# A change to a kernel

A Trainium2 kernel in raw Bass. Each change is traced through the code before it is run; then its result is given, and at the end why.

## The inputs

The reference program's inputs, by name, type and shape:

~~~text
x: float32 [2048, 256]
adj: int32 [2048, 2048]
L0_gnn_in_W: float32 [256, 256]
L0_gnn_in_b: float32 [256]
L0_gnn_out_W: float32 [256, 256]
L0_gnn_out_b: float32 [256]
L0_gnn_r_W: float32 [256, 768]
L0_gnn_r_b: float32 [256]
L0_gnn_z_W: float32 [256, 768]
L0_gnn_z_b: float32 [256]
L0_gnn_h_W: float32 [256, 768]
L0_gnn_h_b: float32 [256]
L0_gnn_o1_W: float32 [256, 256]
L0_gnn_o1_b: float32 [256]
L0_gnn_o2_W: float32 [256, 256]
L0_gnn_o2_b: float32 [256]
L1_gnn_w_self: float32 [256, 256]
L1_gnn_w_neigh: float32 [256, 256]
~~~

## The kernel

This version passes the check below. Parts that the changes do not touch are left out, as marked.

~~~python
from contextlib import ExitStack
import concourse.bass as bass
from concourse import mybir
ALU = mybir.AluOpType
ACT = mybir.ActivationFunctionType
AX = mybir.AxisListType
F32 = mybir.dt.float32
F16 = mybir.dt.float16
I32 = mybir.dt.int32
P = 128
N = 2048
D = 256
STEPS = 5
TILES = N // P
CHUNK = 512
CHUNKS = N // CHUNK
PER_CHUNK = CHUNK // P
FT = D // P
KT = 3 * FT
UNITS = 3 * FT
R, Z, H = 0, 1, 2
HI, LO = 0, 1
EPS = 1e-5
STATE_SCALE = 2.0 ** 11
EXP_MASK = 0x7F800000
MANT = 2.0 ** 23
RSQRT_GUESS = 0x5F3759DF
def gnn_kernel(nc, x, adj, in_W, in_b, out_W, out_b, r_W, r_b, z_W, z_b, h_W, h_b,
               o1_W, o1_b, o2_W, o2_b, w_self, w_neigh, out):
    ctx = ExitStack()
    with ctx:
        ctx.enter_context(nc.allow_non_contiguous_dma(reason="biases as columns, 256 numbers each"))
        def sb(name, shape, dt):
            return ctx.enter_context(nc.sbuf_tensor(name, shape, dt))
        def sem(name):
            return ctx.enter_context(nc.semaphore(name))
        A16 = sb("A16", [P, TILES, N], F16)
        AT16 = sb("AT16", [P, TILES, TILES, P], F16)
        state_n = sb("state_n", [P, 2, TILES, D], F16)
        state_t = sb("state_t", [P, FT, N], F32)
# ... lines 41 to 43 left out
        work = sb("work", [P, 18 * 512], F16)
# ... lines 45 to 47 left out
        rowmax = sb("rowmax", [P, UNITS], F32)
        sigma = sb("sigma", [P, UNITS], F32)
# ... lines 50 to 52 left out
        o1b = sb("o1b", [P, FT], F32)
        deg_col = sb("deg_col", [P, TILES], F32)
        stats = sb("stats", [P, PER_CHUNK, 6], F32)
        mv = sb("mv", [P, TILES, 2], F32)
        half_v = sb("half_v", [P, TILES], F32)
        rstd = sb("rstd", [P, TILES], F32)
# ... lines 59 to 64 left out
        s_col = sb("s_col", [P, TILES], F32)
# ... lines 66 to 73 left out
        DB = D + 1
# ... lines 75 to 77 left out
        late = A16[:, :, :].rearrange("p a n -> p (a n)").bitcast(F32)
        xr = late[:, 0:4096].rearrange("p (t d) -> p t d", d=D)
        x1 = late[:, 4096:8192].rearrange("p (t d) -> p t d", d=D)
        h2 = late[:, 8192:12288].rearrange("p (t d) -> p t d", d=D)
        head_n = late[:, 12288:14336].rearrange("p (w g d) -> p w g d", w=4, g=FT)
        head_t = late[:, 14336:15872].rearrange("p (w k d) -> p w k d", w=3, k=FT)
        o2b_all = late[:, 15872:16128]
        wsum_all = late[:, 16128:16384]
        neigh_t = work[:, 0:1024].bitcast(F32).rearrange("p (k d) -> p k d", k=FT)
        ones32 = work[:, 1024:1280].bitcast(F32)
        th = state_n[:, :, :, :].rearrange("p h t d -> p (h t d)").bitcast(F32).rearrange("p (g n) -> p g n", g=FT)
        h2t = state_t
        psum = ctx.enter_context(nc.psum_tensor("psum", [P, 8, CHUNK], F32))
        bank = [psum[:, i, :] for i in range(8)]
        x_loaded = [sem(f"x_loaded{c}") for c in range(CHUNKS)]
# ... lines 93 to 124 left out
        uv_used = sem("uv_used")
# ... lines 126 to 133 left out
        state_new = sem("state_new")
# ... lines 135 to 139 left out
        head_loaded = sem("head_loaded")
        ones_ready = sem("ones_ready")
        xb_ready = sem("xb_ready")
        head_turned = sem("head_turned")
        head_ready = sem("head_ready")
        wsum_summed = sem("wsum_summed")
        wsum_ready = sem("wsum_ready")
        th_summed = sem("th_summed")
        th_ready = sem("th_ready")
        o2_summed = sem("o2_summed")
        o2_taken = sem("o2_taken")
        h2_ready = sem("h2_ready")
        h2_turned = sem("h2_turned")
        h2t_ready = sem("h2t_ready")
        h2col_ready = sem("h2col_ready")
        s_summed = sem("s_summed")
        s_ready = sem("s_ready")
        self_summed = sem("self_summed")
        self_parked = sem("self_parked")
        self_added = sem("self_added")
        out_ready = sem("out_ready")
        stored = sem("stored")
        N_WEIGHT_DMAS = 3 + 2 + 2
        DEG_SPLIT = 1152
        def chunk_of(c):
            return slice(c * CHUNK, (c + 1) * CHUNK)
        def adj_moving(g, jt, c):
            if g < FT:
                return AT16[:, PER_CHUNK * c:PER_CHUNK * (c + 1), jt, :]
            return A16[:, jt, chunk_of(c)]
        def uv_slot(c, g):
            return c % 2 if g == 0 else g + 1
        GROUPS = [(Z, 0, 4), (Z, 1, 5), (R, 0, 6), (R, 1, 7), (H, 0, 4), (H, 1, 5)]
        G = len(GROUPS)
        UV = 2 * FT
        TH_BANKS = [(0, 1), (2, 3)]
        OUT_BANKS = [6, 7, 4, 5]
        TURNS = [(0, 1), (2, 3), (0, 1), (6, 7)]
        DEG_BANKS = [6, 7, 6, 7, 4, 5, 6, 7]
        X_SLOT = [0, 0, 1, 1]
        X_BANKS = [0, 6, 2, 0]
        TURN_AT, COMBINE_AT, SCALE_AT, BACK_AT, LOW_AT = 1, 2, 3, 4, 5
        def unit_at(slot, stage):
            return [slot - stage] if 0 <= slot - stage < UNITS else []
        DEG_SLOTS = {9: 0, 10: 1, 13: 2}
        PRODUCTS = {s: [(2, range(s - 1, s))] for s in range(4, TILES)}
# ... lines 186 to 189 left out
        CAST_IN = {s: [s + 1] for s in range(5)}
        CAST_IN[5] = [6, 7]
        CAST_IN.update({s: [s + 2] for s in range(6, TILES - 2)})
        PRODUCTS_LEFT = [(1, range(8, TILES)), (2, [TILES - 1]), (3, range(8, TILES))]
# ... lines 194 to 232 left out
        def _(pool):
            nc.gpsimd.memset(ident[:, :], 0.0).then_inc(ident_zeroed, 1)
            nc.gpsimd.memset(ones16[:, :], 1.0)
            pool.wait_ge(ident_zeroed, 1)
            nc.gpsimd.affine_select(out=ident[:, :], in_=ident[:, :], compare_op=ALU.not_equal, fill=1.0,
                                    base=0, pattern=[[-1, P]], channel_multiplier=1).then_inc(ident_ready, 1)
            pool.wait_ge(ident_ready, 1)
            nc.gpsimd.tensor_copy(ident16[:, :], ident[:, :]).then_inc(ident16_ready, 1)
            left = slice(0, DEG_SPLIT)
            nc.gpsimd.memset(deg_out[:, left], 0.0).then_inc(deg_added, 1)
            for it in range(TILES):
                for c in range(CHUNKS):
                    if X_SLOT[c] == it:
                        pool.wait_ge(h0_ready, c + 1)
                        rows = slice(4 * c, 4 * c + 4)
                        nc.gpsimd.tensor_scalar(state_n[:, HI, rows, :], xs[:, rows, :], STATE_SCALE, None,
                                                ALU.mult).then_inc(h0_hi, 1)
                pool.wait_ge(adj_cast, it + 1)
                pool.wait_ge(deg_added, it + 1)
                nc.gpsimd.tensor_tensor(deg_out[:, left], deg_out[:, left], A16[:, it, left],
                                        ALU.add).then_inc(deg_added, 1)
            pool.wait_ge(uv_summed, STEPS * CHUNKS * UV)
            pool.wait_ge(uv_used, STEPS * CHUNKS)
            nc.gpsimd.memset(ones32, 1.0).then_inc(ones_ready, 1)
            pool.wait_ge(head_loaded, 16 * 5)
            pool.wait_ge(xr_loaded, 16 * CHUNKS)
            for t in range(TILES):
                nc.gpsimd.tensor_tensor(xr[:, t, :], xr[:, t, :], o2b_all, ALU.add).then_inc(xb_ready, 1)
        @block.scalar
        def _(act):
# ... lines 263 to 313 left out
            def split_uv(t, c, g):
                act.wait_ge(uv_summed, t * (CHUNKS * UV) + UV * c + g + 1)
                user = c - 1 if g == 0 else c
                if user >= 1:
                    act.wait_ge(uv_used, t * CHUNKS + user)
                nc.scalar.activation(uv[:, uv_slot(c, g), HI, :], bank[g], ACT.Copy,
                                     scale=u_scale[:, 0:1]).then_inc(uv_hi, 1)
            def split_nodes(t, c):
                for j, b in enumerate(TURNS[c]):
                    act.wait_ge(turned, t * (2 * CHUNKS) + 2 * c + j + 1)
                    nc.scalar.activation(state_n[:, HI, 4 * c + 2 * j:4 * c + 2 * j + 2, :],
                                         bank[b].rearrange("p (t d) -> p t d", d=D), ACT.Copy,
                                         scale=STATE_SCALE).then_inc(node_hi, 1)
            def switch_on(t, c, n):
                q, m, b = GROUPS[n]
                u = FT * q + m
                act.wait_ge(gate_biased, t * (CHUNKS * G) + G * c + n + 1)
                dst = zt[:, m, :] if q == Z else bank[b]
                nc.scalar.activation(dst, bank[b], ACT.Tanh if q == H else ACT.Sigmoid,
                                     bias=gate_b[:, u:u + 1], scale=inv[:, u:u + 1]).then_inc(gate_on, 1)
            def split_rs(t, c):
                act.wait_ge(gate_summed, t * (CHUNKS * G) + G * c + 4)
                for f in range(FT):
                    act.wait_ge(rs_ready, t * (CHUNKS * FT) + FT * c + f + 1)
                    nc.scalar.activation(ss[:, HI, f, :], bank[6 + f], ACT.Copy,
                                         scale=k_scale[:, 0:1]).then_inc(rs_hi, 1)
            def turned_heads():
                for w in range(4):
                    act.wait_ge(head_turned, w + 1)
                    if w == 3:
                        act.wait_ge(uv_used, STEPS * CHUNKS)
                    dst = head_t[:, w, :, :] if w < 3 else neigh_t
                    nc.scalar.activation(dst, bank[w].rearrange("p (k d) -> p k d", k=FT),
                                         ACT.Copy).then_inc(head_ready, 1)
            def hidden_on(c):
                for g in range(FT):
                    act.wait_ge(th_summed, FT * c + g + 1)
                    nc.scalar.activation(th[:, g, chunk_of(c)], bank[TH_BANKS[c % 2][g]], ACT.Tanh,
                                         bias=o1b[:, g:g + 1]).then_inc(th_ready, 1)
            def step(t, final):
                for c in range(CHUNKS):
                    last = c == CHUNKS - 1
                    if not last:
                        split_uv(t, c + 1, 0)
                    for n in range(4):
                        switch_on(t, c, n)
                        if last and n < 3 and not final:
                            split_nodes(t, n)
                    split_rs(t, c)
                    if not last:
                        split_uv(t, c + 1, 1)
                    elif final:
                        turned_heads()
                        hidden_on(0)
                    switch_on(t, c, 4)
                    switch_on(t, c, 5)
                    if not last:
                        split_state(t, c + 1)
                        split_uv(t, c + 1, 2)
                        split_uv(t, c + 1, 3)
                if not final:
                    split_state(t + 1, 0)
                    split_nodes(t, CHUNKS - 1)
                    for g in range(UV):
                        split_uv(t + 1, 0, g)
# ... lines 379 to 384 left out
            with act.Fori(0, STEPS - 1) as t:
                step(t, False)
            step(STEPS - 1, True)
            for c in range(1, CHUNKS):
                hidden_on(c)
            act.wait_ge(wsum_summed, 1)
            nc.scalar.activation(wsum_all, bank[3][:, 0:D], ACT.Copy).then_inc(wsum_ready, 1)
            for c in range(CHUNKS):
                for f in range(FT):
                    act.wait_ge(h2_turned, FT * c + f + 1)
                    nc.scalar.activation(h2t[:, f, chunk_of(c)], bank[(FT * c + f) % 3],
                                         ACT.Copy).then_inc(h2t_ready, 1)
                if c == 1:
                    act.wait_ge(h2col_ready, 1)
                    for b in range(2):
                        act.wait_ge(self_summed, b + 1)
                        nc.scalar.activation(h2[:, 2 * b:2 * b + 2, :],
                                             bank[OUT_BANKS[b]].rearrange("p (t d) -> p t d", d=D),
                                             ACT.Copy).then_inc(self_parked, 1)
        @block.vector
        def _(dve):
            chain = [0]
            def link(ins):
                chain[0] += 1
                ins.then_inc(dve_chain, 1)
                dve.wait_ge(dve_chain, chain[0])
            def inverse_root(sl):
                link(nc.vector.tensor_scalar(tmp[:, sl], mv[:, sl, 1], EPS, None, ALU.add))
                link(nc.vector.tensor_scalar(half_v[:, sl], tmp[:, sl], -0.5, None, ALU.mult))
                link(nc.vector.tensor_scalar(rstd[:, sl].bitcast(I32), tmp[:, sl].bitcast(I32), 1, None,
                                             ALU.logical_shift_right))
                link(nc.vector.tensor_scalar(rstd[:, sl].bitcast(I32), rstd[:, sl].bitcast(I32), -1.0,
                                             float(RSQRT_GUESS), ALU.mult, ALU.add))
                for _ in range(3):
                    link(nc.vector.tensor_tensor(tmp[:, sl], rstd[:, sl], rstd[:, sl], ALU.mult))
                    link(nc.vector.tensor_tensor(tmp[:, sl], tmp[:, sl], half_v[:, sl], ALU.mult))
                    link(nc.vector.scalar_tensor_tensor(rstd[:, sl], tmp[:, sl], 1.5, rstd[:, sl],
                                                        ALU.add, ALU.mult))
            def power_of_two(dst, src, exponent):
                link(nc.vector.tensor_scalar(dst.bitcast(I32), src.bitcast(I32), EXP_MASK, None, ALU.bitwise_and))
                link(nc.vector.tensor_scalar(dst.bitcast(I32), dst.bitcast(I32), -1.0, (exponent + 254) * MANT,
                                             ALU.mult, ALU.add))
# ... lines 427 to 505 left out
            for s in range(2):
                link(nc.vector.tensor_tensor(c_gate[:, :, s], c_gate[:, :, s], sigma[:, :], ALU.mult))
            nc.vector.reciprocal(inv[:, :], sigma[:, :]).then_inc(scales_ready, 1)
            LINKS = CHUNKS * (G + 2 * FT)
            links = [0]
            def step_link(t, ins):
                links[0] += 1
                ins.then_inc(step_chain, 1)
                dve.wait_ge(step_chain, t * LINKS + links[0])
            def split_state(t, c):
# ... lines 516 to 520 left out
            def split_uv(t, c, g):
                dve.wait_ge(uv_hi, t * (CHUNKS * UV) + UV * c + g + 1)
                slot = uv_slot(c, g)
                nc.vector.scalar_tensor_tensor(uv[:, slot, LO, :], bank[g], u_scale[:, 0:1],
                                               uv[:, slot, HI, :], ALU.mult, ALU.subtract).then_inc(uv_split, 1)
            def split_nodes(t, c):
                for j, b in enumerate(TURNS[c]):
                    dve.wait_ge(node_hi, t * (2 * CHUNKS) + 2 * c + j + 1)
                    rows = slice(4 * c + 2 * j, 4 * c + 2 * j + 2)
                    nc.vector.scalar_tensor_tensor(state_n[:, LO, rows, :],
                                                   bank[b].rearrange("p (t d) -> p t d", d=D),
                                                   STATE_SCALE, state_n[:, HI, rows, :],
                                                   ALU.mult, ALU.subtract).then_inc(node_split, 1)
            def add_degrees(t, c, n):
                q, m, b = GROUPS[n]
                u = FT * q + m
                dve.wait_ge(gate_summed, t * (CHUNKS * G) + G * c + n + 1)
                step_link(t, nc.vector.scalar_tensor_tensor(bank[b], deg_in[:, chunk_of(c)],
                                                            c_gate[:, u, 0:1], bank[b], ALU.mult, ALU.add))
                nc.vector.scalar_tensor_tensor(bank[b], deg_out[:, chunk_of(c)], c_gate[:, u, 1:2],
                                               bank[b], ALU.mult, ALU.add).then_inc(gate_biased, 1)
            def reset_state(t, c, f):
                dve.wait_ge(gate_on, t * (CHUNKS * G) + G * c + 2 + f + 1)
                nc.vector.tensor_tensor(bank[6 + f], bank[6 + f], state_t[:, f, chunk_of(c)],
                                        ALU.mult).then_inc(rs_ready, 1)
            def split_rs(t, c):
                for f in range(FT):
                    dve.wait_ge(rs_hi, t * (CHUNKS * FT) + FT * c + f + 1)
                    nc.vector.scalar_tensor_tensor(ss[:, LO, f, :], bank[6 + f], k_scale[:, 0:1],
                                                   ss[:, HI, f, :], ALU.mult, ALU.subtract).then_inc(rs_split, 1)
            def update(t, c, f):
                dve.wait_ge(gate_on, t * (CHUNKS * G) + G * c + 4 + f + 1)
                h = bank[4 + f]
                st = state_t[:, f, chunk_of(c)]
                step_link(t, nc.vector.tensor_tensor(h, h, st, ALU.subtract))
                step_link(t, nc.vector.tensor_tensor(h, h, zt[:, f, :], ALU.mult))
                nc.vector.tensor_tensor(st, h, st, ALU.add).then_inc(state_new, 1)
            def step(t, final):
                links[0] = 0
                for c in range(CHUNKS):
                    last = c == CHUNKS - 1
                    if not last:
                        split_uv(t, c + 1, 0)
                    for n in range(4):
                        add_degrees(t, c, n)
                        if n >= 2:
                            reset_state(t, c, n - 2)
                        if last and n < 3 and not final:
                            split_nodes(t, n)
                    split_rs(t, c)
                    if not last:
                        split_uv(t, c + 1, 1)
                    add_degrees(t, c, 4)
                    add_degrees(t, c, 5)
                    update(t, c, 0)
                    update(t, c, 1)
                    if not last:
                        split_state(t, c + 1)
                        split_uv(t, c + 1, 2)
                        split_uv(t, c + 1, 3)
                if not final:
                    split_state(t + 1, 0)
                    split_nodes(t, CHUNKS - 1)
                    for g in range(UV):
                        split_uv(t + 1, 0, g)
# ... lines 586 to 589 left out
            with dve.Fori(0, STEPS - 1) as t:
                step(t, False)
            step(STEPS - 1, True)
            dve.wait_ge(head_loaded, 16 * 5)
            for c in range(CHUNKS):
                for j in range(2):
                    dve.wait_ge(xb_ready, 4 * c + 2 * j + 2)
                    dve.wait_ge(o2_summed, 2 * c + j + 1)
                    rows = slice(4 * c + 2 * j, 4 * c + 2 * j + 2)
                    link(nc.vector.tensor_tensor(x1[:, rows, :],
                                                 bank[OUT_BANKS[(2 * c + j) % 4]].rearrange("p (t d) -> p t d", d=D),
                                                 xr[:, rows, :], ALU.add))
                    nc.vector.engine_nop().then_inc(o2_taken, 1)
                for j in range(4):
                    ins = nc.vector.bn_stats(stats[:, j, :], x1[:, 4 * c + j, :])
                link(ins)
                for j in range(4):
                    ins = nc.vector.bn_aggr(mv[:, 4 * c + j, :], stats[:, j, :])
                link(ins)
                sl = slice(4 * c, 4 * c + 4)
                inverse_root(sl)
                for j in range(4 * c, 4 * c + 4):
                    ins = nc.vector.tensor_scalar(h2[:, j, :], x1[:, j, :], mv[:, j, 0:1], rstd[:, j:j + 1],
                                                  ALU.subtract, ALU.mult)
                link(ins)
                nc.vector.tensor_scalar(h2[:, sl, :], h2[:, sl, :], 0.0, None, ALU.max).then_inc(h2_ready, 1)
                dve.wait_ge(h2_ready, c + 1)
                link(nc.vector.tensor_scalar(h2col[:, sl, 0], h2[:, sl, 0], STATE_SCALE, None, ALU.mult))
                nc.vector.scalar_tensor_tensor(h2col[:, sl, 1], h2[:, sl, 0], STATE_SCALE, h2col[:, sl, 0],
                                               ALU.mult, ALU.subtract).then_inc(h2col_ready, 1)
            dve.wait_ge(s_summed, 1)
            link(nc.vector.tensor_reduce(s_col[:, :], bank[3][:, 0:2 * TILES].rearrange("p (t s) -> p t s", s=2),
                                         AX.X, ALU.add))
            link(nc.vector.tensor_scalar(deg_col[:, :], deg_col[:, :], 0.0, 1.0 / STATE_SCALE, ALU.is_gt, ALU.mult))
            link(nc.vector.tensor_tensor(s_col[:, :], s_col[:, :], deg_col[:, :], ALU.mult))
            dve.wait_ge(wsum_ready, 1)
            flat = "p t d -> p (t d)"
            for b in range(2 * CHUNKS):
                if b < 2:
                    dve.wait_ge(self_parked, b + 1)
                    own = h2[:, 2 * b:2 * b + 2, :]
                else:
                    dve.wait_ge(self_summed, b + 1)
                    own = bank[OUT_BANKS[b % 4]].rearrange("p (t d) -> p t d", d=D)
                for i in range(2):
                    n = 2 * b + i
                    ins = nc.vector.scalar_tensor_tensor(h2[:, n, :], wsum_all, s_col[:, n:n + 1], own[:, i, :],
                                                         ALU.mult, ALU.add)
                link(ins)
                if b >= 2:
                    nc.vector.engine_nop().then_inc(self_added, 1)
                rows = slice(2 * b, 2 * b + 2)
                nc.vector.scalar_tensor_tensor(x1[:, rows, :].rearrange(flat), h2[:, rows, :].rearrange(flat), 0.0,
                                               x1[:, rows, :].rearrange(flat), ALU.max, ALU.add).then_inc(out_ready, 1)
        @block.tensor
        def _(pe):
# ... lines 646 to 731 left out
            def whole_group(t, c, g):
                pe.wait_ge(uv_split, t * (CHUNKS * UV) + UV * (c - 1) + g + 1)
                sum_group(c, g, range(TILES))
# ... lines 735 to 771 left out
            def turn_heads():
                pe.wait_ge(uv_split, STEPS * CHUNKS * UV)
                pe.wait_ge(head_loaded, 16 * 5)
                for w in range(4):
                    for k in range(FT):
                        for g in range(FT):
                            last = nc.tensor.transpose(bank[w][:, k * D + g * P:k * D + (g + 1) * P],
                                                       head_n[:, w, g, k * P:(k + 1) * P], ident[:, :])
                    last.then_inc(head_turned, 1)
            def first_layer_hidden(c):
                pe.wait_ge(head_ready, 2 if c == 0 else 4)
                pe.wait_ge(state_new, STEPS * CHUNKS * FT + FT * (c + 1))
                if c >= 2:
                    pe.wait_ge(th_ready, FT * (c - 1))
                for g, b in enumerate(TH_BANKS[c % 2]):
                    for k in range(FT):
                        last = mm(bank[b], head_t[:, 0, k, g * P:(g + 1) * P],
                                  state_t[:, k, chunk_of(c)], start=(k == 0), stop=(k == FT - 1))
                    last.then_inc(th_summed, 1)
            def step(t, final):
                for c in range(CHUNKS):
                    last_chunk = c == CHUNKS - 1
                    if not last_chunk:
                        whole_group(t, c + 1, 0)
                    for n in range(4):
                        gates_rz(t, c, n)
                        if last_chunk and n < 3 and not final:
                            if n == 0:
                                pe.wait_ge(uv_split, t * (CHUNKS * UV) + UV * c + 2)
                            elif n == 1:
                                pe.wait_ge(uv_split, t * (CHUNKS * UV) + UV * c + 4)
                            else:
                                pe.wait_ge(node_split, (t + 1) * (2 * CHUNKS) + 2)
                            turn(t, n)
                    if last_chunk and final:
                        turn_heads()
                    gates_h_uv(t, c)
                    if not last_chunk:
                        whole_group(t, c + 1, 1)
                    elif final:
                        first_layer_hidden(0)
                    gates_h_rs(t, c)
                    if not last_chunk:
                        whole_group(t, c + 1, 2)
                        whole_group(t, c + 1, 3)
                if not final:
                    pe.wait_ge(node_split, (t + 1) * (2 * CHUNKS) + 2 * (CHUNKS - 1))
                    for g in range(UV):
                        if g == UV - 1:
                            turn(t, CHUNKS - 1)
                        sum_group(0, g, range(0, TILES - 4))
                    pe.wait_ge(node_split, (t + 2) * (2 * CHUNKS))
                    for g in range(UV):
                        sum_group(0, g, range(TILES - 4, TILES))
            with pe.Fori(0, STEPS - 1) as t:
                step(t, False)
            step(STEPS - 1, True)
            def first_layer_out(c):
                pe.wait_ge(th_ready, FT * (c + 1))
                for j in range(2):
                    b = 2 * c + j
                    if b == 2:
                        pe.wait_ge(state_new, (STEPS + 1) * (CHUNKS * FT))
                    if b >= 4:
                        pe.wait_ge(o2_taken, b - 3)
                    for i in range(2):
                        n = 2 * b + i
                        for k in range(FT):
                            last = mm(bank[OUT_BANKS[b % 4]][:, i * D:(i + 1) * D], th[:, k, n * P:(n + 1) * P],
                                      head_t[:, 1, k, :], start=(k == 0), stop=(k == FT - 1))
                    last.then_inc(o2_summed, 1)
            def turn_h2(c):
                pe.wait_ge(h2_ready, c + 1)
                for f in range(FT):
                    b = FT * c + f
                    if b >= 3:
                        pe.wait_ge(h2t_ready, b - 2)
                    for j in range(4):
                        last = nc.tensor.transpose(bank[b % 3][:, j * P:(j + 1) * P],
                                                   h2[:, 4 * c + j, f * P:(f + 1) * P], ident[:, :])
                    last.then_inc(h2_turned, 1)
            def sum_neighbours(c):
                pe.wait_ge(h2col_ready, c + 1)
                for jt in range(4 * c, 4 * c + 4):
                    for it in range(TILES):
                        last = mm(bank[3][:, 2 * it:2 * it + 2], AT16[:, it, jt, :], h2col[:, jt, :],
                                  start=(jt == 0 and it == 0), stop=(jt == TILES - 1), skip_group_check=True)
                if c == CHUNKS - 1:
                    last.then_inc(s_summed, 1)
            def own_term(c):
                pe.wait_ge(h2t_ready, FT * (c + 1))
                for j in range(2):
                    b = 2 * c + j
                    if b < 4:
                        pe.wait_ge(o2_taken, 4 + b + 1)
                    elif b < 6:
                        pe.wait_ge(self_parked, b - 3)
                    else:
                        pe.wait_ge(self_added, b - 5)
                    for i in range(2):
                        n = 2 * b + i
                        for k in range(FT):
                            last = mm(bank[OUT_BANKS[b % 4]][:, i * D:(i + 1) * D], h2t[:, k, n * P:(n + 1) * P],
                                      head_t[:, 2, k, :], start=(k == 0), stop=(k == FT - 1))
                    last.then_inc(self_summed, 1)
            first_layer_hidden(1)
            first_layer_out(0)
            first_layer_hidden(2)
            first_layer_out(1)
            first_layer_hidden(3)
            first_layer_out(2)
            pe.wait_ge(th_ready, FT * CHUNKS)
            pe.wait_ge(ones_ready, 1)
            for k in range(FT):
                last = mm(bank[3][:, 0:D], ones32, neigh_t[:, k, :], start=(k == 0), stop=(k == FT - 1))
# ... lines 887 to 900 left out
_INS = ['x', 'adj', 'L0_gnn_in_W', 'L0_gnn_in_b', 'L0_gnn_out_W', 'L0_gnn_out_b', 'L0_gnn_r_W', 'L0_gnn_r_b',
        'L0_gnn_z_W', 'L0_gnn_z_b', 'L0_gnn_h_W', 'L0_gnn_h_b', 'L0_gnn_o1_W', 'L0_gnn_o1_b', 'L0_gnn_o2_W',
        'L0_gnn_o2_b', 'L1_gnn_w_self', 'L1_gnn_w_neigh']
def kernel(**inputs):
# ... lines 905 to 909 left out
    for name in _INS:
        a = np.ascontiguousarray(inputs[name])
        arrays[name + "_dram"] = a
        args.append(nc.dram_tensor(name + "_dram", a.shape, mybir.dt.from_np(a.dtype), kind="ExternalInput").ap())
    out = nc.dram_tensor("out_dram", (N, D), F32, kind="ExternalOutput").ap()
# ... lines 915 to 918 left out
~~~

## The check

Each version is built for the chip and then run in the instruction-level simulator with its race detector on. The run must end, and the outputs must be finite and agree with the reference within bounds. A version can fail by a data race, a semaphore race, a deadlock, NaN or inf, wrong values, a read of memory that it has not written, or a refusal by the build. The simulator fills memory that was never written with NaN and refuses most reads of bytes that still belong to an earlier tile. The race detector takes semaphore waits and drains, with what follows from them, as order. Queue order serves between TensorE's matmuls and transposes, except in the row-tile case below; on another engine it does not order a compute instruction's write after an earlier compute instruction's read, whatever the distance. It also counts as data races, when nothing orders them, two engines on one PSUM bank and 32-partition quadrant, reads included; two matmuls from different row tiles of one tiling mode into one bank and quadrant; and two Pool instructions in which different Q7 cores both read or both write the same 16 partitions, the cores being counted from each operand's start partition. A wait on an engine's compute instruction covers its earlier compute instructions. Most reads of SBUF or PSUM bytes last written under another tensor's name are refused, padding included.

## Change 1, to the kernel above

~~~diff
--- before.py
+++ after.py
@@ -22,6 +22,7 @@
 HI, LO = 0, 1
 EPS = 1e-5
 STATE_SCALE = 2.0 ** 11
+TH_SCALE = 2.0 ** 15
 EXP_MASK = 0x7F800000
 MANT = 2.0 ** 23
 RSQRT_GUESS = 0x5F3759DF
@@ -80,13 +81,20 @@
         x1 = late[:, 4096:8192].rearrange("p (t d) -> p t d", d=D)
         h2 = late[:, 8192:12288].rearrange("p (t d) -> p t d", d=D)
         head_n = late[:, 12288:14336].rearrange("p (w g d) -> p w g d", w=4, g=FT)
-        head_t = late[:, 14336:15872].rearrange("p (w k d) -> p w k d", w=3, k=FT)
+        head_t = A16[:, :, :].rearrange("p a n -> p (a n)")[:, 2 * 14336:2 * 15872].rearrange(
+            "p (h w k d) -> p h w k d", h=2, w=3, k=FT)
         o2b_all = late[:, 15872:16128]
         wsum_all = late[:, 16128:16384]
-        neigh_t = work[:, 0:1024].bitcast(F32).rearrange("p (k d) -> p k d", k=FT)
-        ones32 = work[:, 1024:1280].bitcast(F32)
-        th = state_n[:, :, :, :].rearrange("p h t d -> p (h t d)").bitcast(F32).rearrange("p (g n) -> p g n", g=FT)
-        h2t = state_t
+        fin = A16[:, :, :].rearrange("p a n -> p (a n)")[:, 2 * 8192:2 * 12288].rearrange(
+            "p (c h f n) -> p c h f n", c=CHUNKS, h=2, f=FT)
+        neigh_t = work[:, 1024:2048].bitcast(F32).rearrange("p (k d) -> p k d", k=FT)
+        ones32 = work[:, 0:256].bitcast(F32)
+        th = state_n[:, :, :, :].rearrange("p h t d -> p (h t d)").rearrange("p (h g n) -> p h g n", h=2, g=FT)
+        h2t = state_t[:, :, :].rearrange("p f n -> p (f n)").bitcast(F16).rearrange("p (h f n) -> p h f n", h=2, f=FT)
+        head_max = rowmax[:, 0:3]
+        head_scale = sigma[:, 0:3]
+        head_inv = sigma[:, 3:6]
+        shift = half_v
         psum = ctx.enter_context(nc.psum_tensor("psum", [P, 8, CHUNK], F32))
         bank = [psum[:, i, :] for i in range(8)]
         x_loaded = [sem(f"x_loaded{c}") for c in range(CHUNKS)]
@@ -140,8 +148,20 @@
         head_loaded = sem("head_loaded")
         ones_ready = sem("ones_ready")
         xb_ready = sem("xb_ready")
+        head_maxed = sem("head_maxed")
+        head_max_summed = sem("head_max_summed")
+        head_scaled = sem("head_scaled")
         head_turned = sem("head_turned")
-        head_ready = sem("head_ready")
+        head_hi = sem("head_hi")
+        head_split = sem("head_split")
+        neigh_ready = sem("neigh_ready")
+        final_hi = sem("final_hi")
+        final_split = sem("final_split")
+        th_hi = sem("th_hi")
+        th_split = sem("th_split")
+        norm_ready = sem("norm_ready")
+        h2t_hi = sem("h2t_hi")
+        h2t_split = sem("h2t_split")
         wsum_summed = sem("wsum_summed")
         wsum_ready = sem("wsum_ready")
         th_summed = sem("th_summed")
@@ -150,13 +170,11 @@
         o2_taken = sem("o2_taken")
         h2_ready = sem("h2_ready")
         h2_turned = sem("h2_turned")
-        h2t_ready = sem("h2t_ready")
         h2col_ready = sem("h2col_ready")
         s_summed = sem("s_summed")
         s_ready = sem("s_ready")
         self_summed = sem("self_summed")
         self_parked = sem("self_parked")
-        self_added = sem("self_added")
         out_ready = sem("out_ready")
         stored = sem("stored")
         N_WEIGHT_DMAS = 3 + 2 + 2
@@ -174,6 +192,7 @@
         UV = 2 * FT
         TH_BANKS = [(0, 1), (2, 3)]
         OUT_BANKS = [6, 7, 4, 5]
+        H2_BANKS = [(0, 1), (2, 4), (5, 0), (1, 2)]
         TURNS = [(0, 1), (2, 3), (0, 1), (6, 7)]
         DEG_BANKS = [6, 7, 6, 7, 4, 5, 6, 7]
         X_SLOT = [0, 0, 1, 1]
@@ -252,7 +271,7 @@
                 nc.gpsimd.tensor_tensor(deg_out[:, left], deg_out[:, left], A16[:, it, left],
                                         ALU.add).then_inc(deg_added, 1)
             pool.wait_ge(uv_summed, STEPS * CHUNKS * UV)
-            pool.wait_ge(uv_used, STEPS * CHUNKS)
+            pool.wait_ge(uv_used, STEPS * CHUNKS - 1)
             nc.gpsimd.memset(ones32, 1.0).then_inc(ones_ready, 1)
             pool.wait_ge(head_loaded, 16 * 5)
             pool.wait_ge(xr_loaded, 16 * CHUNKS)
@@ -337,19 +356,29 @@
                     act.wait_ge(rs_ready, t * (CHUNKS * FT) + FT * c + f + 1)
                     nc.scalar.activation(ss[:, HI, f, :], bank[6 + f], ACT.Copy,
                                          scale=k_scale[:, 0:1]).then_inc(rs_hi, 1)
+            def split_final(c):
+                act.wait_ge(state_new, STEPS * CHUNKS * FT + FT * (c + 1))
+                nc.scalar.activation(fin[:, c, HI, :, :], state_t[:, :, chunk_of(c)], ACT.Copy,
+                                     scale=STATE_SCALE).then_inc(final_hi, 1)
             def turned_heads():
-                for w in range(4):
+                act.wait_ge(head_scaled, 1)
+                for w in range(3):
                     act.wait_ge(head_turned, w + 1)
-                    if w == 3:
-                        act.wait_ge(uv_used, STEPS * CHUNKS)
-                    dst = head_t[:, w, :, :] if w < 3 else neigh_t
-                    nc.scalar.activation(dst, bank[w].rearrange("p (k d) -> p k d", k=FT),
-                                         ACT.Copy).then_inc(head_ready, 1)
+                    nc.scalar.activation(head_t[:, HI, w, :, :], bank[w].rearrange("p (k d) -> p k d", k=FT),
+                                         ACT.Copy, scale=head_scale[:, w:w + 1]).then_inc(head_hi, 1)
+                act.wait_ge(head_turned, 4)
+                act.wait_ge(uv_used, STEPS * CHUNKS)
+                nc.scalar.activation(neigh_t, bank[3].rearrange("p (k d) -> p k d", k=FT),
+                                     ACT.Copy).then_inc(neigh_ready, 1)
             def hidden_on(c):
-                for g in range(FT):
+                for g, b in enumerate(TH_BANKS[c % 2]):
                     act.wait_ge(th_summed, FT * c + g + 1)
-                    nc.scalar.activation(th[:, g, chunk_of(c)], bank[TH_BANKS[c % 2][g]], ACT.Tanh,
-                                         bias=o1b[:, g:g + 1]).then_inc(th_ready, 1)
+                    nc.scalar.activation(bank[b], bank[b], ACT.Tanh, bias=o1b[:, g:g + 1],
+                                         scale=head_inv[:, 0:1]).then_inc(th_ready, 1)
+                for g, b in enumerate(TH_BANKS[c % 2]):
+                    act.wait_ge(th_ready, FT * c + g + 1)
+                    nc.scalar.activation(th[:, HI, g, chunk_of(c)], bank[b], ACT.Copy,
+                                         scale=TH_SCALE).then_inc(th_hi, 1)
             def step(t, final):
                 for c in range(CHUNKS):
                     last = c == CHUNKS - 1
@@ -357,8 +386,8 @@
                         split_uv(t, c + 1, 0)
                     for n in range(4):
                         switch_on(t, c, n)
-                        if last and n < 3 and not final:
-                            split_nodes(t, n)
+                        if last and n < 3:
+                            split_final(n) if final else split_nodes(t, n)
                     split_rs(t, c)
                     if not last:
                         split_uv(t, c + 1, 1)
@@ -385,22 +414,40 @@
             with act.Fori(0, STEPS - 1) as t:
                 step(t, False)
             step(STEPS - 1, True)
+            split_final(CHUNKS - 1)
             for c in range(1, CHUNKS):
                 hidden_on(c)
             act.wait_ge(wsum_summed, 1)
             nc.scalar.activation(wsum_all, bank[3][:, 0:D], ACT.Copy).then_inc(wsum_ready, 1)
-            for c in range(CHUNKS):
-                for f in range(FT):
+            def normalise(c):
+                act.wait_ge(norm_ready, c // 2 + 1)
+                for j in range(4 * c, 4 * c + 4):
+                    ins = nc.scalar.activation(h2[:, j, :], x1[:, j, :], ACT.Relu, bias=shift[:, j:j + 1],
+                                               scale=rstd[:, j:j + 1])
+                ins.then_inc(h2_ready, 1)
+            def turned_h2(c):
+                for f, b in enumerate(H2_BANKS[c]):
                     act.wait_ge(h2_turned, FT * c + f + 1)
-                    nc.scalar.activation(h2t[:, f, chunk_of(c)], bank[(FT * c + f) % 3],
-                                         ACT.Copy).then_inc(h2t_ready, 1)
-                if c == 1:
-                    act.wait_ge(h2col_ready, 1)
-                    for b in range(2):
-                        act.wait_ge(self_summed, b + 1)
-                        nc.scalar.activation(h2[:, 2 * b:2 * b + 2, :],
-                                             bank[OUT_BANKS[b]].rearrange("p (t d) -> p t d", d=D),
-                                             ACT.Copy).then_inc(self_parked, 1)
+                    nc.scalar.activation(h2t[:, HI, f, chunk_of(c)], bank[b], ACT.Copy,
+                                         scale=STATE_SCALE).then_inc(h2t_hi, 1)
+            def park(c):
+                act.wait_ge(h2col_ready, c + 1)
+                for b in range(2 * c, 2 * c + 2):
+                    act.wait_ge(self_summed, b + 1)
+                    nc.scalar.activation(h2[:, 2 * b:2 * b + 2, :],
+                                         bank[OUT_BANKS[b % 4]].rearrange("p (t d) -> p t d", d=D),
+                                         ACT.Copy, scale=head_inv[:, 2:3]).then_inc(self_parked, 1)
+            normalise(0)
+            normalise(1)
+            turned_h2(0)
+            turned_h2(1)
+            normalise(2)
+            normalise(3)
+            park(0)
+            turned_h2(2)
+            turned_h2(3)
+            for c in range(1, CHUNKS):
+                park(c)
         @block.vector
         def _(dve):
             chain = [0]
@@ -506,6 +553,35 @@
             for s in range(2):
                 link(nc.vector.tensor_tensor(c_gate[:, :, s], c_gate[:, :, s], sigma[:, :], ALU.mult))
             nc.vector.reciprocal(inv[:, :], sigma[:, :]).then_inc(scales_ready, 1)
+            def split_final(c):
+                dve.wait_ge(final_hi, c + 1)
+                nc.vector.scalar_tensor_tensor(fin[:, c, LO, :, :], state_t[:, :, chunk_of(c)], STATE_SCALE,
+                                               fin[:, c, HI, :, :], ALU.mult, ALU.subtract).then_inc(final_split, 1)
+            def max_heads():
+                dve.wait_ge(head_loaded, 16 * 5)
+                nc.vector.tensor_reduce(head_max, head_n[:, 0:3, :, :].rearrange("p w g d -> p w (g d)"), AX.X,
+                                        ALU.max, apply_absolute_value=True).then_inc(head_maxed, 1)
+            def scale_heads():
+                dve.wait_ge(head_max_summed, 1)
+                link(nc.vector.tensor_scalar(head_max, bank[3][:, 0:3], 2.0 ** -100, None, ALU.max))
+                power_of_two(head_scale, head_max, 14)
+                link(nc.vector.reciprocal(head_inv, head_scale))
+                nc.vector.tensor_scalar(head_inv[:, 1:2], head_inv[:, 1:2], 1.0 / TH_SCALE, None, ALU.mult)
+                nc.vector.tensor_scalar(head_inv[:, 2:3], head_inv[:, 2:3], 1.0 / STATE_SCALE, None, ALU.mult)
+                nc.vector.tensor_scalar(head_inv[:, 0:1], head_inv[:, 0:1], 1.0 / STATE_SCALE, None,
+                                        ALU.mult).then_inc(head_scaled, 1)
+            def split_heads():
+                for w in range(3):
+                    dve.wait_ge(head_hi, w + 1)
+                    nc.vector.scalar_tensor_tensor(head_t[:, LO, w, :, :], bank[w].rearrange("p (k d) -> p k d", k=FT),
+                                                   head_scale[:, w:w + 1], head_t[:, HI, w, :, :],
+                                                   ALU.mult, ALU.subtract).then_inc(head_split, 1)
+            def split_hidden(c):
+                for g, b in enumerate(TH_BANKS[c % 2]):
+                    dve.wait_ge(th_hi, FT * c + g + 1)
+                    nc.vector.scalar_tensor_tensor(th[:, LO, g, chunk_of(c)], bank[b], TH_SCALE,
+                                                   th[:, HI, g, chunk_of(c)],
+                                                   ALU.mult, ALU.subtract).then_inc(th_split, 1)
             LINKS = CHUNKS * (G + 2 * FT)
             links = [0]
             def step_link(t, ins):
@@ -565,11 +641,17 @@
                         add_degrees(t, c, n)
                         if n >= 2:
                             reset_state(t, c, n - 2)
-                        if last and n < 3 and not final:
-                            split_nodes(t, n)
+                        if last and n < 3:
+                            split_final(n) if final else split_nodes(t, n)
+                        if last and n == 2 and final:
+                            max_heads()
                     split_rs(t, c)
                     if not last:
                         split_uv(t, c + 1, 1)
+                    elif final:
+                        scale_heads()
+                        split_heads()
+                        split_hidden(0)
                     add_degrees(t, c, 4)
                     add_degrees(t, c, 5)
                     update(t, c, 0)
@@ -590,33 +672,58 @@
             with dve.Fori(0, STEPS - 1) as t:
                 step(t, False)
             step(STEPS - 1, True)
-            dve.wait_ge(head_loaded, 16 * 5)
-            for c in range(CHUNKS):
+            def first_layer(c):
                 for j in range(2):
-                    dve.wait_ge(xb_ready, 4 * c + 2 * j + 2)
-                    dve.wait_ge(o2_summed, 2 * c + j + 1)
-                    rows = slice(4 * c + 2 * j, 4 * c + 2 * j + 2)
-                    link(nc.vector.tensor_tensor(x1[:, rows, :],
-                                                 bank[OUT_BANKS[(2 * c + j) % 4]].rearrange("p (t d) -> p t d", d=D),
-                                                 xr[:, rows, :], ALU.add))
-                    nc.vector.engine_nop().then_inc(o2_taken, 1)
+                    b = 2 * c + j
+                    dve.wait_ge(xb_ready, 2 * b + 2)
+                    dve.wait_ge(o2_summed, b + 1)
+                    rows = slice(2 * b, 2 * b + 2)
+                    ins = nc.vector.scalar_tensor_tensor(x1[:, rows, :],
+                                                         bank[OUT_BANKS[b % 4]].rearrange("p (t d) -> p t d", d=D),
+                                                         head_inv[:, 1:2], xr[:, rows, :], ALU.mult, ALU.add)
+                    ins.then_inc(o2_taken, 1)
+                dve.wait_ge(o2_taken, 2 * c + 2)
                 for j in range(4):
                     ins = nc.vector.bn_stats(stats[:, j, :], x1[:, 4 * c + j, :])
                 link(ins)
                 for j in range(4):
                     ins = nc.vector.bn_aggr(mv[:, 4 * c + j, :], stats[:, j, :])
                 link(ins)
+            def norms(pair):
+                sl = slice(8 * pair, 8 * pair + 8)
+                inverse_root(sl)
+                nc.vector.scalar_tensor_tensor(shift[:, sl], mv[:, sl, 0], -1.0, rstd[:, sl],
+                                               ALU.mult, ALU.mult).then_inc(norm_ready, 1)
+            def split_column(c):
                 sl = slice(4 * c, 4 * c + 4)
-                inverse_root(sl)
-                for j in range(4 * c, 4 * c + 4):
-                    ins = nc.vector.tensor_scalar(h2[:, j, :], x1[:, j, :], mv[:, j, 0:1], rstd[:, j:j + 1],
-                                                  ALU.subtract, ALU.mult)
-                link(ins)
-                nc.vector.tensor_scalar(h2[:, sl, :], h2[:, sl, :], 0.0, None, ALU.max).then_inc(h2_ready, 1)
                 dve.wait_ge(h2_ready, c + 1)
                 link(nc.vector.tensor_scalar(h2col[:, sl, 0], h2[:, sl, 0], STATE_SCALE, None, ALU.mult))
                 nc.vector.scalar_tensor_tensor(h2col[:, sl, 1], h2[:, sl, 0], STATE_SCALE, h2col[:, sl, 0],
                                                ALU.mult, ALU.subtract).then_inc(h2col_ready, 1)
+            def split_h2(c):
+                for f, b in enumerate(H2_BANKS[c]):
+                    dve.wait_ge(h2t_hi, FT * c + f + 1)
+                    nc.vector.scalar_tensor_tensor(h2t[:, LO, f, chunk_of(c)], bank[b], STATE_SCALE,
+                                                   h2t[:, HI, f, chunk_of(c)],
+                                                   ALU.mult, ALU.subtract).then_inc(h2t_split, 1)
+            split_final(CHUNKS - 1)
+            split_hidden(1)
+            first_layer(0)
+            split_hidden(2)
+            first_layer(1)
+            split_hidden(3)
+            norms(0)
+            split_column(0)
+            split_column(1)
+            first_layer(2)
+            first_layer(3)
+            norms(1)
+            split_h2(0)
+            split_h2(1)
+            split_column(2)
+            split_column(3)
+            split_h2(2)
+            split_h2(3)
             dve.wait_ge(s_summed, 1)
             link(nc.vector.tensor_reduce(s_col[:, :], bank[3][:, 0:2 * TILES].rearrange("p (t s) -> p t s", s=2),
                                          AX.X, ALU.add))
@@ -625,19 +732,11 @@
             dve.wait_ge(wsum_ready, 1)
             flat = "p t d -> p (t d)"
             for b in range(2 * CHUNKS):
-                if b < 2:
-                    dve.wait_ge(self_parked, b + 1)
-                    own = h2[:, 2 * b:2 * b + 2, :]
-                else:
-                    dve.wait_ge(self_summed, b + 1)
-                    own = bank[OUT_BANKS[b % 4]].rearrange("p (t d) -> p t d", d=D)
-                for i in range(2):
-                    n = 2 * b + i
-                    ins = nc.vector.scalar_tensor_tensor(h2[:, n, :], wsum_all, s_col[:, n:n + 1], own[:, i, :],
+                dve.wait_ge(self_parked, b + 1)
+                for n in (2 * b, 2 * b + 1):
+                    ins = nc.vector.scalar_tensor_tensor(h2[:, n, :], wsum_all, s_col[:, n:n + 1], h2[:, n, :],
                                                          ALU.mult, ALU.add)
                 link(ins)
-                if b >= 2:
-                    nc.vector.engine_nop().then_inc(self_added, 1)
                 rows = slice(2 * b, 2 * b + 2)
                 nc.vector.scalar_tensor_tensor(x1[:, rows, :].rearrange(flat), h2[:, rows, :].rearrange(flat), 0.0,
                                                x1[:, rows, :].rearrange(flat), ALU.max, ALU.add).then_inc(out_ready, 1)
@@ -772,21 +871,34 @@
             def turn_heads():
                 pe.wait_ge(uv_split, STEPS * CHUNKS * UV)
                 pe.wait_ge(head_loaded, 16 * 5)
+                pe.wait_ge(head_maxed, 1)
+                pe.wait_ge(ones_ready, 1)
+                mm(bank[3][:, 0:3], ones32, head_max, start=True, stop=True).then_inc(head_max_summed, 1)
                 for w in range(4):
+                    if w == 3:
+                        pe.wait_ge(head_scaled, 1)
                     for k in range(FT):
                         for g in range(FT):
                             last = nc.tensor.transpose(bank[w][:, k * D + g * P:k * D + (g + 1) * P],
                                                        head_n[:, w, g, k * P:(k + 1) * P], ident[:, :])
                     last.then_inc(head_turned, 1)
+            def three_passes(dst, w, k, x):
+                for j, (wp, xp) in enumerate(((HI, HI), (HI, LO), (LO, HI))):
+                    last = mm(dst, x[xp], head_t[:, wp, w, k, :],
+                              start=(k == 0 and j == 0), stop=(k == FT - 1 and j == 2))
+                return last
             def first_layer_hidden(c):
-                pe.wait_ge(head_ready, 2 if c == 0 else 4)
-                pe.wait_ge(state_new, STEPS * CHUNKS * FT + FT * (c + 1))
+                pe.wait_ge(head_split, 2 if c == 0 else 3)
+                if c == 1:
+                    pe.wait_ge(neigh_ready, 1)
+                pe.wait_ge(final_split, c + 1)
                 if c >= 2:
-                    pe.wait_ge(th_ready, FT * (c - 1))
+                    pe.wait_ge(th_split, FT * (c - 1))
                 for g, b in enumerate(TH_BANKS[c % 2]):
                     for k in range(FT):
-                        last = mm(bank[b], head_t[:, 0, k, g * P:(g + 1) * P],
-                                  state_t[:, k, chunk_of(c)], start=(k == 0), stop=(k == FT - 1))
+                        for j, (wp, xp) in enumerate(((HI, HI), (LO, HI), (HI, LO))):
+                            last = mm(bank[b], head_t[:, wp, 0, k, g * P:(g + 1) * P], fin[:, c, xp, k, :],
+                                      start=(k == 0 and j == 0), stop=(k == FT - 1 and j == 2))
                     last.then_inc(th_summed, 1)
             def step(t, final):
                 for c in range(CHUNKS):
@@ -827,7 +939,7 @@
                 step(t, False)
             step(STEPS - 1, True)
             def first_layer_out(c):
-                pe.wait_ge(th_ready, FT * (c + 1))
+                pe.wait_ge(th_split, FT * (c + 1))
                 for j in range(2):
                     b = 2 * c + j
                     if b == 2:
@@ -837,17 +949,18 @@
                     for i in range(2):
                         n = 2 * b + i
                         for k in range(FT):
-                            last = mm(bank[OUT_BANKS[b % 4]][:, i * D:(i + 1) * D], th[:, k, n * P:(n + 1) * P],
-                                      head_t[:, 1, k, :], start=(k == 0), stop=(k == FT - 1))
+                            last = three_passes(bank[OUT_BANKS[b % 4]][:, i * D:(i + 1) * D], 1, k,
+                                                [th[:, h, k, n * P:(n + 1) * P] for h in (HI, LO)])
                     last.then_inc(o2_summed, 1)
             def turn_h2(c):
                 pe.wait_ge(h2_ready, c + 1)
-                for f in range(FT):
-                    b = FT * c + f
-                    if b >= 3:
-                        pe.wait_ge(h2t_ready, b - 2)
+                for f, b in enumerate(H2_BANKS[c]):
+                    if b in OUT_BANKS:
+                        pe.wait_ge(o2_taken, OUT_BANKS.index(b) + 5)
+                    elif c >= 2:
+                        pe.wait_ge(h2t_split, c)
                     for j in range(4):
-                        last = nc.tensor.transpose(bank[b % 3][:, j * P:(j + 1) * P],
+                        last = nc.tensor.transpose(bank[b][:, j * P:(j + 1) * P],
                                                    h2[:, 4 * c + j, f * P:(f + 1) * P], ident[:, :])
                     last.then_inc(h2_turned, 1)
             def sum_neighbours(c):
@@ -859,20 +972,20 @@
                 if c == CHUNKS - 1:
                     last.then_inc(s_summed, 1)
             def own_term(c):
-                pe.wait_ge(h2t_ready, FT * (c + 1))
+                pe.wait_ge(h2t_split, FT * (c + 1))
+                if c == 1:
+                    pe.wait_ge(h2t_split, 5)
                 for j in range(2):
                     b = 2 * c + j
                     if b < 4:
                         pe.wait_ge(o2_taken, 4 + b + 1)
-                    elif b < 6:
+                    else:
                         pe.wait_ge(self_parked, b - 3)
-                    else:
-                        pe.wait_ge(self_added, b - 5)
                     for i in range(2):
                         n = 2 * b + i
                         for k in range(FT):
-                            last = mm(bank[OUT_BANKS[b % 4]][:, i * D:(i + 1) * D], h2t[:, k, n * P:(n + 1) * P],
-                                      head_t[:, 2, k, :], start=(k == 0), stop=(k == FT - 1))
+                            last = three_passes(bank[OUT_BANKS[b % 4]][:, i * D:(i + 1) * D], 2, k,
+                                                [h2t[:, h, k, n * P:(n + 1) * P] for h in (HI, LO)])
                     last.then_inc(self_summed, 1)
             first_layer_hidden(1)
             first_layer_out(0)
@@ -880,7 +993,7 @@
             first_layer_out(1)
             first_layer_hidden(3)
             first_layer_out(2)
-            pe.wait_ge(th_ready, FT * CHUNKS)
+            pe.wait_ge(th_split, FT * CHUNKS)
             pe.wait_ge(ones_ready, 1)
             for k in range(FT):
                 last = mm(bank[3][:, 0:D], ones32, neigh_t[:, k, :], start=(k == 0), stop=(k == FT - 1))
~~~

### Trace

1. Hunks in order.
- `TH_SCALE` is new.
- `head_t` becomes fp16 hi/lo in A16; `fin` takes `late[8192:12288]`, the bytes of `h2`; `neigh_t` and `ones32` move within `work`; `th` and `h2t` become fp16 pairs in `state_n` and `state_t`; `head_max`, `head_scale`, `head_inv`, `shift` reuse `rowmax`, `sigma`, `half_v`.
- Semaphores are replaced, and `H2_BANKS` is added.
- Pool waits `uv_used` 19, not 20.
- ACT: `split_final`, `turned_heads`, `hidden_on`, and a new tail.
- DVE: head scaling, splits, a reordered tail, final adds only from parked rows.
- PE: `head_max` sum, three fp16 passes, new waits.

2. Sizes. `head_t` spans 31744-28672 = 3072 fp16 = 2*3*2*256. `fin` is 8192 = 4*2*2*512. `th` is 2*2*2048 = 8192, equal to `state_n`. `h2t` is 8192 fp16, equal to `state_t`'s 4096 fp32. All are views of the same tensors, so no byte changes its tensor's name.

3. Is A16 still read when `fin` is written? ACT reaches `split_final(0)` after `switch_on(t, 3, 0)`, which waits `gate_biased`, itself after `gate_summed` of chunk 3. PE issued `whole_group(t, 3, 2)` and `(t, 3, 3)` earlier. The Trainium skill says matmuls complete in program order, so A16's last reads are over. State: `state_new` 40+2(c+1); eight initial plus 32 from four steps plus 2(c+1) gives the same count.

4. Does the 19 let the memset hit live `uv` bytes? `uv_slot` alternates 0,1 for g = 0; chunk 3 uses slot 1, chunk 2 slot 0. By `uv[:, slot, HI, :]` a slot is 1024 fp16. `ones32` is [0:256], slot 0, finished at the 19th `uv_used`; `neigh_t` is [1024:2048], slot 1, guarded by 20. The definition of `uv` is left out; five slots from offset 0 fit the waits in `split_uv`.

5. Does PE hang in `turn_heads` on `ones_ready`? Count 19 comes from chunk 2's `gates_h_uv`, before this point. `head_maxed` comes from DVE after n = 2; DVE needs `final_hi` 3, which ACT gives after `switch_on(2)`. None needs chunk 3's `gates_h_uv`. DVE then runs n = 3, `split_rs`, `scale_heads`; ACT runs `split_rs`, then waits `head_scaled`. PE had issued `gates_rz` n = 3 earlier. `max_heads` waits `head_loaded` 80 one gate earlier than PE formerly did; the load's own wait is left out, but it has to follow only the A16 reads.

6. Bank 3 in `turn_heads`: `uv_split` 80 frees it. The sum lands in columns 0:3, DVE reads it, and the w = 3 transposes wait `head_scaled`, whose increment is on the last scale instruction and so covers that read. Banks 0 to 2: ACT reads, DVE waits `head_hi` w+1, PE's `first_layer_hidden(0)` waits `head_split` 2, and c = 1 waits 3 and `neigh_ready`. No two engines meet.

7. Scaling. Exponent field 268-E gives 2^(14-e); the sum of maxima bounds each weight, so scaled weights stay under 2^15. The floor 2^-100 gives field 241, finite. `head_inv` columns divide by 2^11, 2^15, 2^11 for o1, o2, self, matching `fin`, `th`, `h2t`. Tanh times 2^15 fits fp16; h2 after normalising is at most 16, times 2^11 is 32768. The three final multiplies touch distinct columns after a linked reciprocal. DVE's later reads of `head_inv` follow `head_hi` waits, which follow `head_scaled`.

8. `hidden_on` writes Tanh into PSUM as fp32, legal for ACT, then waits `th_ready` before its own read. DVE waits `th_hi`. PE reuses banks at c = 2 after `th_split` 2, c = 3 after 4. `th` overlays `state_n`, whose last PE reads precede `uv_summed` 80.

9. Does `h2` overwrite live `fin`? `normalise(0)` waits `norm_ready` 1; DVE gives it after `split_hidden(3)`, which needs `th_summed` 8, so every `fin` read is done. `h2t` over `state_t` likewise follows `split_final(3)` on both engines. `shift` overwrites `half_v` after the linked inverse root.

10. The DVE tail replaces the link and nop with `o2_taken`. The wait `2 * c + 2` covers both x1 writes before `bn_stats`. `stats` reuse follows the link on `bn_aggr`.

11. Queue walk. PE: hidden(1), out(0), hidden(2), out(1), hidden(3), out(2). DVE: final(3), hidden(1), first(0), hidden(2), first(1), hidden(3). PE hidden(3) needs `th_split` 4 and `final_split` 4, both early in DVE's list; out(2) needs `o2_taken` 1 and 2, from first(0). wsum waits `th_split` 8. ACT then normalises 0 and 1; DVE splits the columns, then first(2) and first(3), which needs out(3) from left-out lines.

12. `turn_h2` banks. c = 0: 0,1, free at `th_split` 8. c = 1: 2, and 4 after `o2_taken` 7. c = 2: 5 after `o2_taken` 8, 0 after `h2t_split` 2. c = 3: 1,2 after `h2t_split` 3, whose third split is bank 2's. `own_term(1)` writes 4 and 5; count 4 covers bank 4, and the extra 5 covers bank 5's transposes.

13. Is that 5 a hang? It needs `turn_h2(2)` issued before `own_term(1)`. It also needs ACT past `park(0)`, hence `own_term(0)` earlier. The calling order is left out, so it cannot be confirmed. An order of turn(c+1) then own(c) runs: own(0) uses split 2; park(0); turned(2); split 5; own(1); turn(3); own(2) with parked 1,2; own(3) with parked 3,4 from park(1), which follows turned(3).

14. `park` overwrites h2 rows after `h2col_ready` c+1 (DVE's reads) and `self_summed` (the PE transposes of that chunk precede it). The final DVE loop waits `self_parked` b+1 and links before the x1 add. The removed `self_added` waits are replaced by `self_parked` for b >= 4.

15. Every traced access has a closing wait. The riskiest new access is the transposed h2 in bank 5, closed by `pe.wait_ge(h2t_split, 5)`, which also carries the main residual risk through the unseen PE order. The forecast is a pass; failing that, a deadlock there.

Verdict before the run: it passes the check (chance of passing: 82 in 100).

### Result

The version passed the check.

## Why change 1 passed

A near version failed with a data race:

~~~text
RaceCondition: Single-core race (core 0)
WRITE(work) without proper synchronization with prior op READ(work) which is PE instruction #5128, but this WRITE is only synchronized with PE instructions through #5120.
Prior Instruction I-4615 :  PE Matmult out=[dt.float32@psum_set+2048:[[4096, 128], [1, 512]]] in=[dt.float16@work_set+1024:[[9216, 128], [1, 512]], dt.float16@W16_set+6144:[[9216, 128], [1, 128]]] start_tensor_calc=False stop_tensor_calc=False tile_size=(128, 128) tile_position=(0, 0) 
Current Instruction I-193 :  PL Memset wait:S[uv_used]>=19 out=[dt.float32@work_set+512:[[4608, 128], [1, 128]]] mode=Const constant=1065353216  update:S[ones_ready]++1
~~~

From that version to this one:

~~~diff
--- before.py
+++ after.py
@@ -88,6 +88,6 @@
         fin = A16[:, :, :].rearrange("p a n -> p (a n)")[:, 2 * 8192:2 * 12288].rearrange(
             "p (c h f n) -> p c h f n", c=CHUNKS, h=2, f=FT)
-        neigh_t = work[:, 0:1024].bitcast(F32).rearrange("p (k d) -> p k d", k=FT)
-        ones32 = work[:, 1024:1280].bitcast(F32)
+        neigh_t = work[:, 1024:2048].bitcast(F32).rearrange("p (k d) -> p k d", k=FT)
+        ones32 = work[:, 0:256].bitcast(F32)
         th = state_n[:, :, :, :].rearrange("p h t d -> p (h t d)").rearrange("p (h g n) -> p h g n", h=2, g=FT)
         h2t = state_t[:, :, :].rearrange("p f n -> p (f n)").bitcast(F16).rearrange("p (h f n) -> p h f n", h=2, f=FT)
~~~

The easiest place to break was Pool's early fill of ones with `pool.wait_ge(uv_used, STEPS * CHUNKS - 1)`: it proves 5*4-1 = 19 chunks used, not the twentieth. By `return c % 2 if g == 0 else g + 1` chunk 3 sits in slot 1 and chunk 2 in slot 0, and a slot holds 2*512 = 1024 fp16. So `ones32 = work[:, 0:256].bitcast(F32)` lies in slot 0, whose last user the 19 covers. `neigh_t` lies in slot 1, at 1024:2048, and its write waits `act.wait_ge(uv_used, STEPS * CHUNKS)`, the full 20.

The near version placed `ones32` at 1024:1280, slot 1. The message names the pair: I-193, the Memset on `S[uv_used]>=19` at fp32 offset 512 (fp16 1024), against I-4615, a PE Matmult whose operand starts at fp16 `work_set+1024`. The write was ordered through PE #5120 only; the read is #5128. That the read belongs to the final chunk 3 is likely, and then it stands in `gates_rz`, which is left out: `gates_h_uv` comes only after `turn_heads`, where PE waits `ones_ready`, which this Memset gives.

The deciding rule is the check's: semaphore waits make order, and the message shows it applied. Before the change `ones32` also stood in slot 1, but there Pool waited for 20.

On a chip. No chip run of this version is shown, and a pass in the simulator leaves that open.

The trace in hindsight. Step 4 decided it: slot 0 is finished at 19, slot 1 only at 20. The message's `work_set+1024` supports the slot size taken there. One small slip: step 14, "The removed `self_added` waits are replaced by `self_parked` for b >= 4"; the removed waits served b = 6 and 7 only, since b = 4 and 5 already waited `self_parked`. Steps 4, 5, 8, 11 and 13 rested partly on left-out lines: the definition of `uv`, `gates_h_uv`, `sum_group` and the final PE order. The result settles step 13's open doubt: the run ended, so `pe.wait_ge(h2t_split, 5)` does not hang in the simulator. Step 15 ranked bank 5 as riskiest; the near run broke at step 4's buffer.

To carry over. When a wait on a shared counter is lowered by one so that a write can start earlier, work out which slots the missing count still protects, and check that the written bytes lie in none of them.
